# Moving the rounded high half of the FFN hidden activation from GpSimd to ScalarE

A Trainium2 kernel in raw Bass, reviewed for correctness before it was run.

## The reference

~~~python
import numpy as np
import jax
import jax.numpy as jnp
def _softmax(x, axis=-1):
    return jax.nn.softmax(x, axis=axis)
def _gelu(x):
    return jax.nn.gelu(x, approximate=True)
def _silu(x):
    return jax.nn.silu(x)
def _sigmoid(x):
    return jax.nn.sigmoid(x)
def _layernorm(x, axis=-1, eps=1e-05):
    m = jnp.mean(x, axis=axis, keepdims=True)
    v = jnp.var(x, axis=axis, keepdims=True)
    return (x - m) / jnp.sqrt(v + eps)
def _scatter_add(tgt, idx, src, axis=0):
    return tgt.at[idx].add(src)
def _segment_sum(src, seg, n):
    return jax.ops.segment_sum(src, seg, n)
kernel_name = 'mk_macaron_d1_jaxref_r8_d4d0e9'
def setup_inputs(seed: int=0):
    np.random.seed(seed)
    _w = jnp.asarray
    def _L0_attn_setup():
        import jax, jax.numpy as jnp
        import numpy as np
        EPS = 1e-05
        key = jax.random.key(seed)
        ks = jax.random.split(key, 16)
        B, T, D = (8, 256, 128)
        Hh, KD, VD, LR, GLR = (4, 64, 128, 32, 64)
        s = 0.02
        w = lambda k, shape: jax.random.normal(k, shape, jnp.float32) * s
        return {'hidden_states': jax.random.normal(ks[0], (B, T, D), jnp.float32), 'mu_x': w(ks[1], (D,)), 'W_x1': w(ks[2], (5 * LR, D)), 'W_x2': w(ks[3], (D, 5 * LR)), 'x_bias': jnp.zeros((5, D), jnp.float32), 'W_r': w(ks[4], (KD, D)), 'W_k': w(ks[5], (KD, D)), 'W_v': w(ks[6], (VD, D)), 'W_g': w(ks[7], (VD, D)), 'A_w': w(ks[8], (GLR, D)), 'B_w': w(ks[9], (KD, GLR)), 'b_w': jnp.zeros((KD,), jnp.float32), 'bonus': w(ks[10], (Hh, KD // Hh)), 'gn_weight': jnp.ones((VD,), jnp.float32), 'gn_bias': jnp.zeros((VD,), jnp.float32), 'W_o': w(ks[11], (D, VD))}
    _L0_attn_in = _L0_attn_setup()
    def _L0_ffn_setup():
        import jax, jax.numpy as jnp
        import numpy as np
        B, N, C, F, E, K = (2, 256, 128, 512, 8, 2)
        key = jax.random.key(seed)
        k = jax.random.split(key, 6)
        xavier1 = float(np.sqrt(6.0 / (C + F)))
        xavier2 = float(np.sqrt(6.0 / (F + C)))
        return {'x': jax.random.normal(k[0], (B, N, C), dtype=jnp.float32), 'router_w': jax.random.normal(k[1], (E, C), dtype=jnp.float32) * 0.01, 'w1': jax.random.uniform(k[2], (E, F, C), dtype=jnp.float32, minval=-xavier1, maxval=xavier1), 'b1': jnp.zeros((E, F), dtype=jnp.float32), 'w2': jax.random.uniform(k[3], (E, C, F), dtype=jnp.float32, minval=-xavier2, maxval=xavier2), 'b2': jnp.zeros((E, C), dtype=jnp.float32)}
    _L0_ffn_in = _L0_ffn_setup()
    _d = {'L0_attn_hidden_states': _L0_attn_in['hidden_states'], 'L0_attn_mu_x': _L0_attn_in['mu_x'], 'L0_attn_W_x1': _L0_attn_in['W_x1'], 'L0_attn_W_x2': _L0_attn_in['W_x2'], 'L0_attn_x_bias': _L0_attn_in['x_bias'], 'L0_attn_W_r': _L0_attn_in['W_r'], 'L0_attn_W_k': _L0_attn_in['W_k'], 'L0_attn_W_v': _L0_attn_in['W_v'], 'L0_attn_W_g': _L0_attn_in['W_g'], 'L0_attn_A_w': _L0_attn_in['A_w'], 'L0_attn_B_w': _L0_attn_in['B_w'], 'L0_attn_b_w': _L0_attn_in['b_w'], 'L0_attn_bonus': _L0_attn_in['bonus'], 'L0_attn_gn_weight': _L0_attn_in['gn_weight'], 'L0_attn_gn_bias': _L0_attn_in['gn_bias'], 'L0_attn_W_o': _L0_attn_in['W_o'], 'L0_ffn_router_w': _L0_ffn_in['router_w'], 'L0_ffn_w1': _L0_ffn_in['w1'], 'L0_ffn_b1': _L0_ffn_in['b1'], 'L0_ffn_w2': _L0_ffn_in['w2'], 'L0_ffn_b2': _L0_ffn_in['b2']}
    _x0 = _d['L0_attn_hidden_states']
    _d['L0_attn_hidden_states'] = jax.random.normal(jax.random.fold_in(jax.random.key(seed), 1), (2, 1024, 128), dtype=_x0.dtype)
    del _x0
    return _d
def reference(L0_attn_hidden_states, L0_attn_mu_x, L0_attn_W_x1, L0_attn_W_x2, L0_attn_x_bias, L0_attn_W_r, L0_attn_W_k, L0_attn_W_v, L0_attn_W_g, L0_attn_A_w, L0_attn_B_w, L0_attn_b_w, L0_attn_bonus, L0_attn_gn_weight, L0_attn_gn_bias, L0_attn_W_o, L0_ffn_router_w, L0_ffn_w1, L0_ffn_b1, L0_ffn_w2, L0_ffn_b2):
    def _L0_attn_ref(hidden_states, mu_x, W_x1, W_x2, x_bias, W_r, W_k, W_v, W_g, A_w, B_w, b_w, bonus, gn_weight, gn_bias, W_o):
        import jax, jax.numpy as jnp
        import numpy as np
        EPS = 1e-05
        B, T, D = hidden_states.shape
        Hh = bonus.shape[0]
        x = hidden_states
        shifted = jnp.pad(x, ((0, 0), (1, 0), (0, 0)))[:, :T]
        delta = shifted - x
        lr = W_x1.shape[0] // 5
        z = jnp.tanh((x + delta * mu_x) @ W_x1.T).reshape(B, T, 5, lr)
        mus = jnp.einsum('blnr,dnr->blnd', z, W_x2.reshape(D, 5, lr)) + x_bias
        r_mu, w_mu, k_mu, v_mu, g_mu = (mus[:, :, i] for i in range(5))
        r = (x + delta * r_mu) @ W_r.T
        w = jnp.tanh((x + delta * w_mu) @ A_w.T) @ B_w.T + b_w
        k = (x + delta * k_mu) @ W_k.T
        v = (x + delta * v_mu) @ W_v.T
        g = (x + delta * g_mu) @ W_g.T
        K = W_r.shape[0] // Hh
        V = W_v.shape[0] // Hh
        r = r.reshape(B, T, Hh, K)
        k = k.reshape(B, T, Hh, K)
        w = -jnp.exp(w.reshape(B, T, Hh, K))
        v = v.reshape(B, T, Hh, V)
        u = bonus
        def step(S, inp):
            q_t, k_t, v_t, w_t = inp
            kv = k_t[..., :, None] * v_t[..., None, :]
            o_t = jnp.einsum('bhk,bhkv->bhv', q_t, S + u[None, :, :, None] * kv)
            S = jnp.exp(w_t)[..., None] * S + kv
            return (S, o_t)
        S0 = jnp.zeros((B, Hh, K, V), dtype=x.dtype)
        xs = (jnp.swapaxes(r, 0, 1), jnp.swapaxes(k, 0, 1), jnp.swapaxes(v, 0, 1), jnp.swapaxes(w, 0, 1))
        _, o = jax.lax.scan(step, S0, xs)
        o = jnp.swapaxes(o, 0, 1)
        mean = o.mean(-1, keepdims=True)
        var = o.var(-1, keepdims=True)
        o = (o - mean) / jnp.sqrt(var + EPS)
        o = o.reshape(B, T, Hh * V) * gn_weight + gn_bias
        o = o * jax.nn.silu(g)
        return o @ W_o.T
    def _L0_ffn_ref(x, router_w, w1, b1, w2, b2):
        import jax, jax.numpy as jnp
        import numpy as np
        B, N, C, F, E, K = (2, 256, 128, 512, 8, 2)
        Bb, Nn, Cc = x.shape
        x_flat = x.reshape(-1, Cc)
        logits = jnp.einsum('tc,ec->te', x_flat, router_w)
        probs = jax.nn.softmax(logits, axis=-1)
        top_w, top_idx = jax.lax.top_k(probs, K)
        top_w = top_w / (jnp.sum(top_w, axis=-1, keepdims=True) + 1e-09)
        h = jnp.einsum('tc,efc->tef', x_flat, w1) + b1[None]
        h = jax.nn.relu(h)
        y = jnp.einsum('tef,ecf->tec', h, w2) + b2[None]
        sel = jnp.take_along_axis(y, top_idx[:, :, None], axis=1)
        out = jnp.einsum('tkc,tk->tc', sel, top_w)
        return out.reshape(Bb, Nn, Cc)
    x = L0_attn_hidden_states
    x = x + 0.5 * _L0_ffn_ref(_layernorm(x, axis=-1), L0_ffn_router_w, L0_ffn_w1, L0_ffn_b1, L0_ffn_w2, L0_ffn_b2)
    x = x + _L0_attn_ref(_layernorm(x, axis=-1), L0_attn_mu_x, L0_attn_W_x1, L0_attn_W_x2, L0_attn_x_bias, L0_attn_W_r, L0_attn_W_k, L0_attn_W_v, L0_attn_W_g, L0_attn_A_w, L0_attn_B_w, L0_attn_b_w, L0_attn_bonus, L0_attn_gn_weight, L0_attn_gn_bias, L0_attn_W_o)
    x = x + 0.5 * _L0_ffn_ref(_layernorm(x, axis=-1), L0_ffn_router_w, L0_ffn_w1, L0_ffn_b1, L0_ffn_w2, L0_ffn_b2)
    return x
_drawn_inputs = setup_inputs
def setup_inputs(seed=0):
    import zlib
    import numpy as np
    out = dict(_drawn_inputs(seed))
    spreads = {'L0_attn_x_bias': (0.0, 0.379),
     'L0_attn_b_w': (0.0, 0.8),
     'L0_attn_gn_weight': (1.0, 0.6),
     'L0_attn_gn_bias': (0.0, 0.8),
     'L0_ffn_b1': (0.0, 0.1),
     'L0_ffn_b2': (0.0, 0.1)}
    factors = {'L0_attn_mu_x': 8.0,
     'L0_attn_W_x1': 8.0,
     'L0_attn_W_x2': 8.0,
     'L0_attn_A_w': 8.0,
     'L0_attn_B_w': 8.0,
     'L0_attn_bonus': 8.0}
    for name, (base, spread) in spreads.items():
        noise = np.random.default_rng([zlib.crc32(name.encode()), seed]).standard_normal(out[name].shape)
        drawn = base * np.exp(spread * noise) if base else spread * noise
        out[name] = jnp.asarray(drawn.astype(out[name].dtype))
    for name, factor in factors.items():
        out[name] = (out[name] * factor).astype(out[name].dtype)
    return out
~~~

## The kernel before

This version passed the check below.

~~~python
from contextlib import ExitStack
import concourse.bass as bass
from concourse import mybir
ALU = mybir.AluOpType
ACT = mybir.ActivationFunctionType
AX = mybir.AxisListType
F32 = mybir.dt.float32
F32R = mybir.dt.float32r
P = 128
NB = 2
NT = 512
E, FC = 8, 4
STEPS = NB * E
KD, NH, NV = 16, 4, 32
NG, VG = 2, 16
BH = NB * NH
EPS = 1e-5
STAGES = [(0, None), (1, 0), (0, 1), (1, None)]
LN_OF_FFN = [0, 2, 4, 5]
LN_OF_ATT = {0: 1, 1: 3}
H32, HS, TS, QS, SS = 4, 6, 4, 8, 4
C_ID, C_RED, C_CEN, C_AVG, C_BET, C_TIE = 0, 128, 256, 512, 640, 768
C_SEL = C_TIE + 64
C_ALL = C_SEL + VG * P
W_X1, W_X2, W_X2B, W_R, W_K, W_A, W_B = 0, 160, 288, 416, 480, 544, 608
W_V = 672
W_G = W_V + NG * NB * P
W_O = W_G + NG * NB * P
W_RT = W_O + NG * NB * P
W_B1, W_B2 = W_RT + E, W_RT + E + E * FC
W_MU, W_XB = W_B2 + E, W_B2 + E + 1
W_BW, W_U, W_GW, W_GB = W_XB + 5, W_XB + 6, W_XB + 7, W_XB + 7 + NG
W_ALL = W_GB + NG
def program(nc, xT_in, wexp_in, small_in, const_in, out):
    with ExitStack() as ctx:
        def sb(name, shape, dt=F32):
            return ctx.enter_context(nc.sbuf_tensor(name, shape, dt))
        def sem(name):
            return ctx.enter_context(nc.semaphore(name))
        xT = sb("xT", [P, 2, NB, NT])
        pool_a = sb("pool_a", [P, 10 * NT])
        wraw = pool_a[:, 0:4 * NT].rearrange("p (a n) -> p a n", a=2)
        sel_raw = pool_a[:, 4 * NT:8 * NT]
        u = pool_a[:, :].rearrange("p (i b n) -> p i b n", i=5, b=NB)
        kv = pool_a[:, 0:2 * NT].rearrange("p (a n) -> p a n", a=2)
        o = pool_a[:, 2 * NT:4 * NT].rearrange("p (g n) -> p g n", g=NG)
        S = pool_a[:, 4 * NT:4 * NT + SS * (NT + 1)].rearrange("p (a n) -> p a n", a=SS)
        whi = sb("whi", [P, E, 2, FC, P], F32R)
        wlo = sb("wlo", [P, E, 2, FC, P], F32R)
        small = sb("small", [P, W_ALL])
        const = sb("const", [P, C_SEL])
        sel = sb("sel", [P, VG, P], F32R)
        rwh = sb("rwh", [P, 2, E], F32R)
        mv = sb("mv", [P, 8, 2])
        bst = sb("bst", [P, 8, 6])
        std = sb("std", [P, 8])
        rstd = sb("rstd", [P, 8])
        epsc = sb("epsc", [P, 1])
        xnt = sb("xnt", [P, 8, P])
        aw = xnt[:, 0:4, :].rearrange("p a n -> p (a n)")
        quk = xnt[:, 4:8, :].rearrange("p a n -> p (a n)")
        xhi = sb("xhi", [P, NB, NT], F32R)
        xlo = sb("xlo", [P, NB, NT], F32R)
        rt = sb("rt", [P, 8, 8, E])
        rs = sb("rs", [P, 8, 8])
        gate = sb("gate", [P, 8, E])
        G = sb("G", [P, 2, NT])
        h32 = sb("h32", [P, H32, NT])
        hhi = sb("hhi", [P, HS, NT], F32R)
        hlo = sb("hlo", [P, HS, NT], F32R)
        gy = sb("gy", [P, 2, NT])
        xa = sb("xa", [P, NB, NT + 1])
        qs = sb("qs", [P, QS, NT])
        delta, xm, z0, z1 = qs[:, 0:2, :], qs[:, 2:4, :], qs[:, 4:6, :], qs[0:32, 6:8, :]
        mix = h32
        q = sb("q", [P, NT])
        kk = sb("kk", [P, NT])
        dec = sb("dec", [P, NT])
        vhi = sb("vhi", [P, NG, NT], F32R)
        vlo = sb("vlo", [P, NG, NT], F32R)
        sg = sb("sg", [P, NG, NT])
        carry = sb("carry", [P, NV])
        U = [ctx.enter_context(nc.psum_tensor(f"U{i}", [P, NT], F32)) for i in range(3)]
        Y = [ctx.enter_context(nc.psum_tensor(f"Y{i}", [P, NT], F32)) for i in range(2)]
        R = [ctx.enter_context(nc.psum_tensor(f"R{i}", [P, NT], F32)) for i in range(2)]
        OB = ctx.enter_context(nc.psum_tensor("OB", [P, NT], F32))
        MIXB = U + Y + R + [OB]
        ident = const[:, C_ID:C_ID + P]
        tie = const[:, C_TIE:C_TIE + 64].rearrange("p (t e) -> p t e", e=E)
        def w(at, n, rows=slice(0, P)):
            return small[rows, at:at + n]
        x_in, w_in, small_l, const_l, sel_l, out_done = sem("x_in"), [sem("w_in0"), sem("w_in1")], sem("small_in"), sem("const_in"), sem("sel_in"), sem("out_done")
        whi_s, wlo_s, setup = sem("w_hi"), sem("w_lo"), sem("setup")
        ln_src, ln_var, ln_std, ln_nrm, ln_T = (sem(n) for n in ("ln_src", "ln_var", "ln_std", "ln_nrm", "ln_T"))
        xn_hi, xn_lo, xa_rdy = sem("xn_hi"), sem("xn_lo"), sem("xa_rdy")
        lg, lg_sub, p_exp, gates = sem("logits"), sem("logits_sub"), sem("p_exp"), sem("gates")
        up, h_f, h_hi, h_lo = sem("up"), sem("h_f"), sem("h_hi"), sem("h_lo")
        g_T, g_c, down, comb, acc = sem("g_T"), sem("g_c"), sem("down"), sem("comb"), sem("acc")
        dch, pch, ach = sem("dve_chain"), sem("pool_chain"), sem("act_chain")
        xm_r, z_p, z_r, mus, mterm, u_r = sem("xm_r"), sem("z_p"), sem("z_r"), sem("mus"), sem("mterm"), sem("u_r")
        pr, aw_r, wb_r, att_in = sem("proj"), sem("aw_r"), sem("wb_r"), sem("att_in")
        sg_r, quk_r, bet, bv_r, vlo_r, bet_c, sel_r = sem("sg_r"), sem("quk_r"), sem("beta"), sem("bv_r"), sem("vlo_r"), sem("beta_c"), sem("sel_r")
        vb, kv_r, st_r, qs_r, red, o_r = sem("vb"), sem("kv_r"), sem("st_r"), sem("qs_r"), sem("red"), sem("o_r")
        seed, xa_prev, s_zero = sem("seed"), sem("xa_prev"), sem("s_zero")
        cen, sq_r, var_p, sd_r, yo_r, yp, x_att = sem("cen"), sem("sq_r"), sem("var_p"), sem("sd_r"), sem("yo_r"), sem("yp"), sem("x_att")
        block = ctx.enter_context(nc.Block())
        @block.sync
        def _(sp):
            xi = xT_in.rearrange("p (h b n) -> p h b n", h=2, b=NB)
            sp.dma_start(xT[:, 0, :, :], xi[:, 0]).then_inc(x_in, 16)
            sp.dma_start(const[:, :], const_in[:, 0:C_SEL]).then_inc(const_l, 16)
            for e in range(E):
                if e >= 2:
                    sp.wait_ge(whi_s, e - 1)
                    sp.wait_ge(wlo_s, e - 1)
                sp.dma_start(wraw[:, e % 2, :], wexp_in[:, e * 2 * NT:(e + 1) * 2 * NT]).then_inc(w_in[e % 2], 16)
                if e == 1:
                    sp.dma_start(small[:, :], small_in).then_inc(small_l, 16)
            sp.dma_start(sel_raw, const_in[:, C_SEL:C_ALL]).then_inc(sel_l, 16)
            sp.dma_start(xT[:, 1, :, :], xi[:, 1]).then_inc(x_in, 16)
            ov = out.rearrange("p (h b n) -> p h b n", h=2, b=NB)
            for s in (2, 3):
                for b in range(NB):
                    sp.wait_ge(acc, s * STEPS + (b + 1) * E)
                    sp.dma_start(ov[:, s - 2, b], xT[:, s - 2, b, :]).then_inc(out_done, 16)
            sp.wait_ge(out_done, 64)
        @block.tensor
        def _(pe):
            mm = pe.matmul
            def norm(L, half):
                for b in range(NB):
                    for t in range(4):
                        last = pe.transpose(U[b][:, t * P:(t + 1) * P], xT[:, half, b, t * P:(t + 1) * P], ident)
                last.then_inc(ln_src, 1)
                pe.wait_ge(ln_nrm, L + 1)
                for b in range(NB):
                    for t in range(4):
                        last = pe.transpose(R[b][:, t * P:(t + 1) * P], xnt[:, 4 * b + t, :], ident)
                last.then_inc(ln_T, 1)
            def router(s):
                pe.wait_ge(xn_hi, 2 * s + 2)
                pe.wait_ge(xn_lo, 2 * s + 2)
                for b in range(NB):
                    for t in range(4):
                        dst = OB[:, (4 * b + t) * E:(4 * b + t + 1) * E]
                        for n, (x, r) in enumerate(((xlo, 1), (xlo, 0), (xhi, 1), (xhi, 0))):
                            last = mm(dst, x[:, b, t * P:(t + 1) * P], rwh[:, r, :], start=(n == 0), stop=(n == 3))
                last.then_inc(lg, 1)
            def ffn_up(s, i, f):
                b, e = divmod(i, E)
                n = (s * STEPS + i) * FC + f
                if n >= 3:
                    pe.wait_ge(h_f, n - 2)
                dst = U[n % 3][:, :]
                mm(dst, wlo[:, e, 0, f, :], xhi[:, b, :], start=True, stop=False)
                mm(dst, whi[:, e, 0, f, :], xlo[:, b, :], start=False, stop=False)
                mm(dst, whi[:, e, 0, f, :], xhi[:, b, :], start=False, stop=True).then_inc(up, 1)
            def ffn_down(s, i, f):
                b, e = divmod(i, E)
                g = s * STEPS + i
                n = g * FC + f
                if f == 0 and g >= 2:
                    pe.wait_ge(comb, g - 1)
                pe.wait_ge(h_lo, n + 1)
                dst = Y[g % 2][:, :]
                mm(dst, wlo[:, e, 1, f, :], hhi[:, n % HS, :], start=(f == 0), stop=False)
                mm(dst, whi[:, e, 1, f, :], hlo[:, n % HS, :], start=False, stop=False)
                last = mm(dst, whi[:, e, 1, f, :], hhi[:, n % HS, :], start=False, stop=(f == FC - 1))
                last.then_inc(down, 1)
            def gates_out(s, i, bank):
                b, e = divmod(i, E)
                for t in range(4):
                    col = gate[:, 4 * b + t, e:e + 1].to_broadcast([P, P])
                    last = pe.transpose(R[bank][:, t * P:(t + 1) * P], col, ident)
                last.then_inc(g_T, 1)
            def v_spread(h, m, bank):
                g, j = order(m)
                mm(R[bank][:, :], sel[:, j, :], vlo[:, g, :], start=True, stop=False)
                mm(R[bank][:, :], sel[:, j, :], vhi[:, g, :], start=False, stop=True).then_inc(vb, 1)
            def reduce(h, n):
                pe.wait_ge(qs_r, h * NV + 4 * n + 4)
                if n % 4 == 0:
                    pe.wait_ge(o_r, h * NG + n // 4)
                c0 = C_RED + 32 * (n % 4)
                for c in range(4):
                    last = mm(OB[32 * c:32 * c + 32, :], const[:, c0:c0 + 32], qs[:, (4 * n + c) % QS, :],
                              start=(n % 4 == 0), stop=(n % 4 == 3))
                last.then_inc(red, 1)
            def attention_in(h):
                L = LN_OF_ATT[h]
                norm(L, h)
                pe.wait_ge(xm_r, h + 1)
                pe.wait_ge(xa_rdy, 2 * h + 2)
                for b in range(NB):
                    mm(U[b][:, :], w(W_X1, P), xm[:, b, :], start=True, stop=True)
                    mm(Y[b][0:32, :], w(W_X1 + P, 32), xm[:, b, :], start=True, stop=True).then_inc(z_p, 1)
                pe.wait_ge(z_r, 4 * h + 4)
                for n in range(5 * NB):
                    i, b = divmod(n, NB)
                    if n >= 8:
                        pe.wait_ge(mterm, 10 * h + n - 7)
                    lhsT = w(W_X2, P, slice(32 * i, 32 * i + 32)) if i < 4 else w(W_X2B, P, slice(0, 32))
                    rhs = z0[32 * i:32 * i + 32, b, :] if i < 4 else z1[:, b, :]
                    mm(MIXB[n % 8][:, :], lhsT, rhs, start=True, stop=True).then_inc(mus, 1)
                pe.wait_ge(mterm, 10 * h + 10)
                pe.wait_ge(u_r, 10 * h + 10)
                for b in range(NB):
                    hb = slice(64 * b, 64 * b + 64)
                    mm(U[2][hb, :], w(W_A, 64), u[:, 1, b, :], start=True, stop=True)
                    mm(U[0][hb, :], w(W_R, 64), u[:, 0, b, :], start=True, stop=True)
                    last = mm(U[1][hb, :], w(W_K, 64), u[:, 2, b, :], start=True, stop=True)
                last.then_inc(pr, 1)
                for g in range(NG):
                    for b in range(NB):
                        last = mm(Y[g][:, :], w(W_V + (g * NB + b) * P, P), u[:, 3, b, :], start=(b == 0), stop=(b == 1))
                    last.then_inc(pr, 1)
                for g in range(NG):
                    for b in range(NB):
                        last = mm(R[g][:, :], w(W_G + (g * NB + b) * P, P), u[:, 4, b, :], start=(b == 0), stop=(b == 1))
                    last.then_inc(pr, 1)
                pe.wait_ge(aw_r, h + 1)
                for b in range(NB):
                    hb = slice(64 * b, 64 * b + 64)
                    last = mm(OB[hb, :], w(W_B, 64, hb), aw[hb, :], start=True, stop=True)
                last.then_inc(wb_r, 1)
                pe.wait_ge(quk_r, h + 1)
                mm(U[2][:, :], const[:, C_BET:C_BET + P], quk[:, :], start=True, stop=True).then_inc(bet, 1)
            def attention_out(h):
                pe.wait_ge(o_r, NG * (h + 1))
                for g in range(NG):
                    for g2 in range(NG):
                        c0 = C_CEN if g == g2 else C_CEN + P
                        last = mm(U[g][:, :], const[:, c0:c0 + P], o[:, g2, :], start=(g2 == 0), stop=(g2 == 1))
                    last.then_inc(cen, 1)
                pe.wait_ge(sq_r, NG * (h + 1))
                for g in range(NG):
                    last = mm(U[2][:, :], const[:, C_AVG:C_AVG + P], xm[:, g, :], start=(g == 0), stop=(g == 1))
                last.then_inc(var_p, 1)
                pe.wait_ge(yo_r, NG * (h + 1))
                pe.wait_ge(comb, (h + 2) * STEPS)
                for b in range(NB):
                    for g in range(NG):
                        last = mm(Y[b][:, :], w(W_O + (g * NB + b) * P, P), o[:, g, :], start=(g == 0), stop=(g == 1))
                    last.then_inc(yp, 1)
            pe.wait_ge(const_l, 16)
            pe.wait_ge(x_in, 16)
            for s, (half, h) in enumerate(STAGES):
                if s == 1:
                    pe.wait_ge(x_in, 32)
                if h is not None:
                    if h == 0:
                        pe.wait_ge(small_l, 16)
                    pe.wait_ge(acc, s * STEPS)
                    pe.wait_ge(g_c, s * STEPS)
                    attention_in(h)
                    pe.wait_ge(bv_r, NG * (h + 1))
                    pe.wait_ge(att_in, h + 1)
                    pe.wait_ge(sel_r, 1)
                    pe.wait_ge(vlo_r, NG * (h + 1))
                    pe.wait_ge(sg_r, NG * (h + 1))
                if s >= 2:
                    pe.wait_ge(x_att, NB * (s - 1))
                    pe.wait_ge(g_c, s * STEPS)
                norm(LN_OF_FFN[s], half)
                router(s)
                nr = 0
                for i in range(STEPS + 1):
                    for f in range(FC):
                        if i < STEPS:
                            if s == 0:
                                pe.wait_ge(wlo_s, i % E + 1)
                                pe.wait_ge(whi_s, i % E + 1)
                            ffn_up(s, i, f)
                        if i > 0:
                            ffn_down(s, i - 1, f)
                    if i < STEPS:
                        g = s * STEPS + i
                        pe.wait_ge(gates, s + 1)
                        if h is None:
                            if i >= 2:
                                pe.wait_ge(g_c, g - 1)
                            gates_out(s, i, i % 2)
                        else:
                            if i >= 1:
                                pe.wait_ge(kv_r, h * NV + 2 * i - 1)
                            gates_out(s, i, i % 2)
                            if i >= 1:
                                pe.wait_ge(kv_r, h * NV + 2 * i)
                            v_spread(h, 2 * i, (i + 1) % 2)
                            pe.wait_ge(g_c, g + 1)
                            v_spread(h, 2 * i + 1, i % 2)
                            if i >= 3 and i % 2 == 1:
                                reduce(h, (i - 3) // 2)
                if h is not None:
                    reduce(h, 7)
                    attention_out(h)
        @block.scalar
        def _(act):
            def split_w(e):
                act.wait_ge(w_in[e % 2], 16 * (e // 2 + 1))
                act.activation(whi[:, e].rearrange("p a f n -> p (a f n)"), wraw[:, e % 2, :], ACT.Copy).then_inc(whi_s, 1)
            def norm_std(L):
                act.wait_ge(ln_var, L + 1)
                act.activation(std[:, :], mv[:, :, 1], ACT.Sqrt, bias=epsc[:, 0:1]).then_inc(ln_std, 1)
                act.wait_ge(ln_T, L + 1)
            def attention_in(h):
                norm_std(LN_OF_ATT[h])
                for b in range(NB):
                    act.activation(xa[:, b, 1:NT + 1], R[b][:, :], ACT.Copy).then_inc(xa_rdy, 1)
                for b in range(NB):
                    act.wait_ge(z_p, NB * h + b + 1)
                    act.activation(z0[:, b, :], U[b][:, :], ACT.Tanh).then_inc(z_r, 1)
                    act.activation(z1[:, b, :], Y[b][0:32, :], ACT.Tanh).then_inc(z_r, 1)
                act.wait_ge(pr, 5 * h + 1)
                act.activation(aw[:, :], U[2][:, :], ACT.Tanh).then_inc(aw_r, 1)
                act.activation(q[:, :], U[0][:, :], ACT.Copy).then_inc(ach, 1)
                act.activation(kk[:, :], U[1][:, :], ACT.Copy).then_inc(ach, 1)
                for g in range(NG):
                    act.wait_ge(pr, 5 * h + 2 + g)
                    act.activation(vhi[:, g, :], Y[g][:, :], ACT.Copy).then_inc(ach, 1)
                for g in range(NG):
                    act.wait_ge(pr, 5 * h + 4 + g)
                    act.activation(sg[:, g, :], R[g][:, :], ACT.Tanh, scale=0.5).then_inc(ach, 1)
                act.wait_ge(wb_r, h + 1)
                act.activation(dec[:, :], OB[:, :], ACT.Exp, bias=w(W_BW, 1)).then_inc(ach, 1)
                act.wait_ge(ach, 7 * (h + 1))
                act.activation(dec[:, :], dec[:, :], ACT.Exp, scale=-1.0).then_inc(att_in, 1)
                act.wait_ge(bet, h + 1)
                act.activation(aw[:, :], U[2][:, :], ACT.Copy).then_inc(bet_c, 1)
            def attention_out(h):
                for g in range(NG):
                    act.wait_ge(cen, NG * h + g + 1)
                    act.activation(xm[:, g, :], U[g][:, :], ACT.Square).then_inc(sq_r, 1)
                act.wait_ge(var_p, h + 1)
                act.activation(quk[:, :], U[2][:, :], ACT.Sqrt, bias=epsc[:, 0:1]).then_inc(sd_r, 1)
            act.wait_ge(setup, 1)
            split_w(0)
            split_w(1)
            for s, (half, h) in enumerate(STAGES):
                if h is not None:
                    attention_in(h)
                norm_std(LN_OF_FFN[s])
                for b in range(NB):
                    act.activation(xhi[:, b, :], R[b][:, :], ACT.Copy).then_inc(xn_hi, 1)
                act.wait_ge(lg_sub, s + 1)
                act.activation(rt[:, 1].rearrange("p t e -> p (t e)"), rt[:, 0].rearrange("p t e -> p (t e)"), ACT.Exp).then_inc(p_exp, 1)
                for i in range(STEPS):
                    g = s * STEPS + i
                    if s == 0 and i == 0:
                        act.wait_ge(small_l, 16)
                    for f in range(FC):
                        n = g * FC + f
                        e = i % E
                        act.wait_ge(up, n + 1)
                        if n >= H32:
                            act.wait_ge(h_lo, n - H32 + 1)
                        act.activation(h32[:, n % H32, :], U[n % 3][:, :], ACT.Relu,
                                       bias=w(W_B1 + e * FC + f, 1)).then_inc(h_f, 1)
                    act.wait_ge(g_T, g + 1)
                    if g >= 2:
                        act.wait_ge(comb, g - 1)
                    act.activation(G[:, g % 2, :], R[i % 2][:, :], ACT.Copy).then_inc(g_c, 1)
                    if s == 0 and i + 2 < E:
                        split_w(i + 2)
                if h is not None:
                    attention_out(h)
        @block.vector
        def _(dve):
            count = [0]
            def link(ins):
                count[0] += 1
                ins.then_inc(dch, 1)
                dve.wait_ge(dch, count[0])
            def split_w(e):
                dve.wait_ge(w_in[e % 2], 16 * (e // 2 + 1))
                dve.wait_ge(whi_s, e + 1)
                dve.tensor_tensor(wlo[:, e].rearrange("p a f n -> p (a f n)"), wraw[:, e % 2, :],
                                  whi[:, e].rearrange("p a f n -> p (a f n)"), ALU.subtract).then_inc(wlo_s, 1)
            def norm(L):
                dve.wait_ge(ln_src, L + 1)
                for t in range(8):
                    last = dve.bn_stats(bst[:, t, :], U[t // 4][:, t % 4 * P:(t % 4 + 1) * P])
                link(last)
                for t in range(8):
                    last = dve.bn_aggr(mv[:, t, :], bst[:, t, :])
                last.then_inc(ln_var, 1)
                dve.wait_ge(ln_std, L + 1)
                link(dve.reciprocal(rstd[:, :], std[:, :]))
                for t in range(8):
                    last = dve.tensor_scalar(xnt[:, t, :], U[t // 4][:, t % 4 * P:(t % 4 + 1) * P],
                                             mv[:, t, 0:1], rstd[:, t:t + 1], ALU.subtract, ALU.mult)
                last.then_inc(ln_nrm, 1)
            def bc(x):
                return x.rearrange("p (t a) -> p t a", a=1).to_broadcast([P, 8, E])
            def route(s):
                dve.wait_ge(lg, s + 1)
                L = OB[:, 0:8 * E].rearrange("p (t e) -> p t e", e=E)
                link(dve.tensor_reduce(rs[:, 0], L, AX.X, ALU.max))
                dve.tensor_tensor(rt[:, 0], L, bc(rs[:, 0]), ALU.subtract).then_inc(lg_sub, 1)
                dve.wait_ge(p_exp, s + 1)
                link(dve.tensor_reduce(rs[:, 1], rt[:, 1], AX.X, ALU.add))
                link(dve.reciprocal(rs[:, 2], rs[:, 1]))
                link(dve.tensor_tensor(rt[:, 2], rt[:, 1], bc(rs[:, 2]), ALU.mult))
                pp, ch = rt[:, 2], []
                for n in range(2):
                    m = rs[:, 3 + n]
                    link(dve.tensor_reduce(m, pp, AX.X, ALU.max))
                    link(dve.tensor_tensor(rt[:, 3], pp, bc(m), ALU.is_equal))
                    link(dve.tensor_tensor(rt[:, 3], rt[:, 3], tie, ALU.mult))
                    link(dve.tensor_reduce(rs[:, 5], rt[:, 3], AX.X, ALU.max))
                    link(dve.tensor_tensor(rt[:, 4 + n], tie, bc(rs[:, 5]), ALU.is_equal))
                    if n == 0:
                        link(dve.scalar_tensor_tensor(out=flat(rt[:, 6]), in0=flat(rt[:, 4]), scalar=-2.0, in1=flat(pp), op0=ALU.mult, op1=ALU.add))
                        pp = rt[:, 6]
                link(dve.tensor_tensor(rt[:, 7], rt[:, 4], rt[:, 5], ALU.add))
                link(dve.tensor_tensor(rt[:, 3], rt[:, 7], rt[:, 2], ALU.mult))
                link(dve.scalar_tensor_tensor(out=rs[:, 6], in0=rs[:, 3], scalar=1e-9, in1=rs[:, 4], op0=ALU.add, op1=ALU.add))
                link(dve.reciprocal(rs[:, 7], rs[:, 6]))
                link(dve.tensor_scalar(rs[:, 5], rs[:, 7], 0.5, None, ALU.mult))
                dve.tensor_tensor(gate[:, :, :], rt[:, 3], bc(rs[:, 5]), ALU.mult).then_inc(gates, 1)
            def flat(x):
                return x.rearrange("p t e -> p (t e)")
            def combine(s, i):
                g = s * STEPS + i
                dve.wait_ge(down, (g + 1) * FC)
                dve.wait_ge(g_c, g + 1)
                if g >= 2:
                    dve.wait_ge(acc, g - 1)
                dve.scalar_tensor_tensor(out=gy[:, g % 2, :], in0=Y[g % 2][:, :], scalar=w(W_B2 + i % E, 1),
                                         in1=G[:, g % 2, :], op0=ALU.add, op1=ALU.mult).then_inc(comb, 1)
            def attention_in(h):
                norm(LN_OF_ATT[h])
                dve.wait_ge(xa_rdy, 2 * h + 2)
                if h == 0:
                    link(dve.memset(xa[:, :, 0:1], 0.0))
                link(dve.tensor_tensor(delta[:, :, :], xa[:, :, 0:NT], xa[:, :, 1:NT + 1], ALU.subtract))
                dve.scalar_tensor_tensor(out=xm[:, :, :], in0=delta[:, :, :], scalar=w(W_MU, 1),
                                         in1=xa[:, :, 1:NT + 1], op0=ALU.mult, op1=ALU.add).then_inc(xm_r, 1)
                for n in range(10):
                    i, b = divmod(n, NB)
                    dve.wait_ge(mus, 10 * h + n + 1)
                    if n >= TS:
                        dve.wait_ge(u_r, 10 * h + n - TS + 1)
                    dve.scalar_tensor_tensor(out=mix[:, n % TS, :], in0=MIXB[n % 8][:, :], scalar=w(W_XB + i, 1),
                                             in1=delta[:, b, :], op0=ALU.add, op1=ALU.mult).then_inc(mterm, 1)
                dve.wait_ge(ach, 7 * h + 2)
                dve.scalar_tensor_tensor(out=quk[:, :], in0=q[:, :], scalar=w(W_U, 1), in1=kk[:, :],
                                         op0=ALU.mult, op1=ALU.mult).then_inc(quk_r, 1)
                for g in range(NG):
                    dve.wait_ge(ach, 7 * h + 3 + g)
                    dve.tensor_tensor(vlo[:, g, :], Y[g][:, :], vhi[:, g, :], ALU.subtract).then_inc(vlo_r, 1)
                for g in range(NG):
                    dve.wait_ge(ach, 7 * h + 5 + g)
                    dve.scalar_tensor_tensor(out=sg[:, g, :], in0=sg[:, g, :], scalar=1.0, in1=R[g][:, :],
                                             op0=ALU.add, op1=ALU.mult).then_inc(sg_r, 1)
                dve.wait_ge(bet_c, h + 1)
                for g in range(NG):
                    dve.tensor_tensor(o[:, g, :], Y[g][:, :], aw, ALU.mult).then_inc(bv_r, 1)
                if h == 0:
                    dve.memset(S[:, :, 0:1], 0.0).then_inc(s_zero, 1)
            def scan(h, m):
                n = h * NV + m
                dve.wait_ge(vb, n + 1)
                if n >= 2:
                    dve.wait_ge(st_r, n - 1)
                dve.tensor_tensor(kv[:, n % 2, :], R[v_bank(m)][:, :], kk[:, :], ALU.mult).then_inc(kv_r, 1)
                if n >= SS:
                    dve.wait_ge(qs_r, n - SS + 1)
                init = 0.0
                if h == 1:
                    dve.wait_ge(seed, m + 1)
                    init = carry[:, m:m + 1]
                dve.wait_ge(kv_r, n + 1)
                dve.tensor_tensor_scan(S[:, n % SS, 1:NT + 1], dec[:, :], kv[:, n % 2, :], init,
                                       ALU.mult, ALU.add).then_inc(st_r, 1)
            def take_o(h, g):
                dve.wait_ge(red, h * 8 + 4 * g + 4)
                dve.tensor_tensor(o[:, g, :], OB[:, :], o[:, g, :], ALU.add).then_inc(o_r, 1)
            def attention_out(h):
                dve.wait_ge(sd_r, h + 1)
                link(dve.reciprocal(aw[:, :], quk[:, :]))
                for g in range(NG):
                    link(dve.tensor_tensor(z0[:, g, :], U[g][:, :], aw[:, :], ALU.mult))
                    link(dve.tensor_scalar(z0[:, g, :], z0[:, g, :], w(W_GW + g, 1), w(W_GB + g, 1), ALU.mult, ALU.add))
                    dve.scalar_tensor_tensor(out=o[:, g, :], in0=z0[:, g, :], scalar=0.5, in1=sg[:, g, :],
                                             op0=ALU.mult, op1=ALU.mult).then_inc(yo_r, 1)
                for b in range(NB):
                    dve.wait_ge(yp, NB * h + b + 1)
                    dve.tensor_tensor(xT[:, h, b, :], Y[b][:, :], xT[:, h, b, :], ALU.add).then_inc(x_att, 1)
            dve.memset(epsc[:, :], EPS).then_inc(setup, 1)
            dve.wait_ge(const_l, 16)
            for s, (half, h) in enumerate(STAGES):
                if h is not None:
                    attention_in(h)
                if s == 0:
                    split_w(0)
                norm(LN_OF_FFN[s])
                if s == 0:
                    split_w(1)
                    dve.wait_ge(small_l, 16)
                    link(dve.tensor_copy(rwh[:, 0, :], w(W_RT, E)))
                    link(dve.tensor_tensor(rwh[:, 1, :], w(W_RT, E), rwh[:, 0, :], ALU.subtract))
                for b in range(NB):
                    dve.wait_ge(xn_hi, 2 * s + b + 1)
                    dve.tensor_tensor(xlo[:, b, :], R[b][:, :], xhi[:, b, :], ALU.subtract).then_inc(xn_lo, 1)
                route(s)
                for i in range(STEPS):
                    for f in range(FC):
                        n = (s * STEPS + i) * FC + f
                        dve.wait_ge(h_hi, n + 1)
                        if n >= HS:
                            dve.wait_ge(down, n - HS + 1)
                        dve.tensor_tensor(hlo[:, n % HS, :], h32[:, n % H32, :], hhi[:, n % HS, :], ALU.subtract).then_inc(h_lo, 1)
                    if s == 0 and i + 2 < E:
                        split_w(i + 2)
                    if s == 0 and i == E:
                        dve.wait_ge(sel_l, 16)
                        dve.tensor_copy(sel[:, :, :].rearrange("p j n -> p (j n)"), sel_raw).then_inc(sel_r, 1)
                    if i >= 1:
                        combine(s, i - 1)
                    if h is not None:
                        if i >= 1:
                            scan(h, 2 * i - 2)
                            scan(h, 2 * i - 1)
                        if i == 10:
                            take_o(h, 0)
                if h is not None:
                    scan(h, 2 * STEPS - 2)
                    scan(h, 2 * STEPS - 1)
                combine(s, STEPS - 1)
                if h is not None:
                    take_o(h, 1)
                    attention_out(h)
        @block.gpsimd
        def _(pool):
            def split_h(s, i):
                for f in range(FC):
                    n = (s * STEPS + i) * FC + f
                    pool.wait_ge(h_f, n + 1)
                    if n >= HS:
                        pool.wait_ge(down, n - HS + 1)
                    pool.tensor_copy(hhi[:, n % HS, :], h32[:, n % H32, :]).then_inc(h_hi, 1)
            def add_y(s, half, i):
                b, g = i // E, s * STEPS + i
                pool.wait_ge(comb, g + 1)
                if g >= 1:
                    pool.wait_ge(acc, g)
                pool.tensor_tensor(xT[:, half, b, :], xT[:, half, b, :], gy[:, g % 2, :], ALU.add).then_inc(acc, 1)
            def read_state(h, m):
                n = h * NV + m
                pool.wait_ge(st_r, n + 1)
                if n >= QS:
                    pool.wait_ge(red, (n - QS) // 4 + 1)
                pool.tensor_tensor(qs[:, n % QS, :], q[:, :], S[:, n % SS, 0:NT], ALU.mult).then_inc(qs_r, 1)
                if h == 0:
                    pool.tensor_copy(carry[:, m:m + 1], S[:, n % SS, NT:NT + 1]).then_inc(pch, 1)
            def seed_state(m):
                n = NV + m
                pool.wait_ge(pch, m + 1)
                pool.wait_ge(qs_r, n - SS + 1)
                pool.tensor_copy(S[:, n % SS, 0:1], carry[:, m:m + 1]).then_inc(seed, 1)
            for s, (half, h) in enumerate(STAGES):
                if h is not None:
                    for n in range(10):
                        i, b = divmod(n, NB)
                        pool.wait_ge(mterm, 10 * h + n + 1)
                        pool.tensor_tensor(u[:, i, b, :], mix[:, n % TS, :], xa[:, b, 1:NT + 1], ALU.add).then_inc(u_r, 1)
                    if h == 0:
                        pool.wait_ge(u_r, 10)
                        pool.tensor_copy(xa[:, :, 0:1], xa[:, :, NT:NT + 1]).then_inc(xa_prev, 1)
                if h == 0:
                    pool.wait_ge(s_zero, 1)
                if h == 1:
                    pool.wait_ge(bv_r, 2 * NG)
                    for m in range(2):
                        seed_state(m)
                for i in range(STEPS):
                    split_h(s, i)
                    if i >= 1:
                        if h is not None:
                            for m in (2 * i - 2, 2 * i - 1):
                                read_state(h, m)
                                if h == 1 and m + 2 < NV:
                                    seed_state(m + 2)
                        add_y(s, half, i - 1)
                if h is not None:
                    for m in (2 * STEPS - 2, 2 * STEPS - 1):
                        read_state(h, m)
                add_y(s, half, STEPS - 1)
def order(m):
    g, r = divmod(m, VG)
    n, c = divmod(r, 4)
    return g, 4 * c + n
def v_bank(m):
    i, r = divmod(m, 2)
    return (i + 1) % 2 if r == 0 else i % 2
def lay_out(d):
    import numpy as np
    f = np.float32
    x = np.asarray(d["L0_attn_hidden_states"])
    xT = np.ascontiguousarray(x.reshape(NB, 2, NT, P).transpose(3, 1, 0, 2).reshape(P, 2 * NB * NT))
    w1, w2 = np.asarray(d["L0_ffn_w1"]), np.asarray(d["L0_ffn_w2"])
    wexp = np.zeros((P, E, 2, FC, P), f)
    wexp[:, :, 0] = w1.reshape(E, FC, P, P).transpose(3, 0, 1, 2)
    wexp[:, :, 1] = w2.reshape(E, P, FC, P).transpose(3, 0, 2, 1)
    s = np.zeros((P, W_ALL), f)
    g = {k[8:]: np.asarray(v) for k, v in d.items() if k.startswith("L0_attn_")}
    s[:, W_X1:W_X1 + 160] = g["W_x1"].T
    x2 = g["W_x2"].reshape(P, 5, 32).transpose(1, 2, 0)
    s[:, W_X2:W_X2 + P] = x2[:4].reshape(P, P)
    s[0:32, W_X2B:W_X2B + P] = x2[4]
    s[:, W_R:W_R + 64] = g["W_r"].T
    s[:, W_K:W_K + 64] = g["W_k"].T
    s[:, W_A:W_A + 64] = g["A_w"].T
    s[0:64, W_B:W_B + 64] = s[64:128, W_B:W_B + 64] = g["B_w"].T
    for at, name in ((W_V, "W_v"), (W_G, "W_g")):
        v = s[:, at:at + NG * NB * P].reshape(P, NG, NB, VG, NB, NH)
        src = g[name].reshape(NH, NG, VG, P).transpose(3, 1, 2, 0)
        for b in range(NB):
            v[:, :, b, :, b, :] = src
        s[:, at:at + NG * NB * P] = v.reshape(P, -1)
    v = np.zeros((VG, NB, NH, NG, NB, P), f)
    src = g["W_o"].reshape(P, NH, NG, VG).transpose(3, 1, 2, 0)
    for b in range(NB):
        v[:, b, :, :, b, :] = src
    s[:, W_O:W_O + NG * NB * P] = v.reshape(P, -1)
    s[:, W_RT:W_RT + E] = np.asarray(d["L0_ffn_router_w"]).T
    s[:, W_B1:W_B1 + E * FC] = np.asarray(d["L0_ffn_b1"]).reshape(E * FC, P).T
    s[:, W_B2:W_B2 + E] = np.asarray(d["L0_ffn_b2"]).T
    s[:, W_MU] = g["mu_x"]
    s[:, W_XB:W_XB + 5] = g["x_bias"].T
    s[:, W_BW] = np.tile(g["b_w"], NB)
    s[:, W_U] = np.tile(g["bonus"].reshape(-1), NB)
    for at, name in ((W_GW, "gn_weight"), (W_GB, "gn_bias")):
        src = g[name].reshape(NH, NG, VG).transpose(2, 0, 1)
        s[:, at:at + NG] = np.broadcast_to(src[:, None], (VG, NB, NH, NG)).reshape(P, NG)
    c = np.zeros((P, C_ALL), f)
    eye = np.eye(P, dtype=f)
    c[:, C_ID:C_ID + P] = eye
    bh_v, v_of = np.arange(P) % BH, np.arange(P) // BH
    bh_k = np.arange(P) // KD
    for j in range(VG):
        c[:, C_SEL + j * P:C_SEL + (j + 1) * P] = (v_of[:, None] == j) & (bh_v[:, None] == bh_k[None, :])
    for n in range(4):
        cols = np.arange(32)
        c[:, C_RED + 32 * n:C_RED + 32 * n + 32] = (cols[None, :] // BH == n) & (cols[None, :] % BH == bh_k[:, None])
    same = (bh_v[:, None] == bh_v[None, :]).astype(f) / NV
    c[:, C_CEN:C_CEN + P] = eye - same
    c[:, C_CEN + P:C_CEN + 2 * P] = -same
    c[:, C_AVG:C_AVG + P] = same
    c[:, C_BET:C_BET + P] = bh_k[:, None] == bh_v[None, :]
    c[:, C_TIE:C_TIE + 64] = np.tile(E - np.arange(E), 8)[None, :]
    return {"xT_dram": xT, "wexp_dram": wexp.reshape(P, -1), "small_dram": s, "const_dram": c}
def kernel(**inputs):
    import numpy as np
    import concourse.bacc as bacc
    from concourse.bass_utils import run_bass_kernel_spmd as run
    arrays = lay_out(inputs)
    nc = bacc.Bacc("TRN2", target_bir_lowering=False, num_devices=1)
    args = [nc.dram_tensor(n, a.shape, F32, kind="ExternalInput").ap() for n, a in arrays.items()]
    out = nc.dram_tensor("out_dram", (P, 2 * NB * NT), F32, kind="ExternalOutput").ap()
    program(nc, *args, out)
    r = run(nc, [arrays], core_ids=[0])
    y = r.results[0]["out_dram"].reshape(P, 2, NB, NT)
    return np.ascontiguousarray(y.transpose(2, 1, 3, 0).reshape(NB, 2 * NT, P))
~~~

## The change

The FFN splits each hidden tile into a float32r high part `hhi` and a residual `hlo`. GpSimd used to make `hhi` by copying `h32`. Now ScalarE runs the Relu twice from the same PSUM bank, once into `h32` and once into `hhi`, and signals both with one `h_f`. The semaphore `h_hi` and the pass `split_h` disappear, which takes a hop out of the chain from ScalarE to VectorE and frees GpSimd for the state reads and the residual adds.

~~~diff
--- before.py
+++ after.py
@@ -93,9 +93,9 @@
         whi_s, wlo_s, setup = sem("w_hi"), sem("w_lo"), sem("setup")
         ln_src, ln_var, ln_std, ln_nrm, ln_T = (sem(n) for n in ("ln_src", "ln_var", "ln_std", "ln_nrm", "ln_T"))
         xn_hi, xn_lo, xa_rdy = sem("xn_hi"), sem("xn_lo"), sem("xa_rdy")
         lg, lg_sub, p_exp, gates = sem("logits"), sem("logits_sub"), sem("p_exp"), sem("gates")
-        up, h_f, h_hi, h_lo = sem("up"), sem("h_f"), sem("h_hi"), sem("h_lo")
+        up, h_f, h_lo = sem("up"), sem("h_f"), sem("h_lo")
         g_T, g_c, down, comb, acc = sem("g_T"), sem("g_c"), sem("down"), sem("comb"), sem("acc")
         dch, pch, ach = sem("dve_chain"), sem("pool_chain"), sem("act_chain")
         xm_r, z_p, z_r, mus, mterm, u_r = sem("xm_r"), sem("z_p"), sem("z_r"), sem("mus"), sem("mterm"), sem("u_r")
         pr, aw_r, wb_r, att_in = sem("proj"), sem("aw_r"), sem("wb_r"), sem("att_in")
@@ -353,9 +353,12 @@
                         e = i % E
                         act.wait_ge(up, n + 1)
                         if n >= H32:
                             act.wait_ge(h_lo, n - H32 + 1)
-                        act.activation(h32[:, n % H32, :], U[n % 3][:, :], ACT.Relu,
+                        if n >= HS:
+                            act.wait_ge(down, n - HS + 1)
+                        act.activation(h32[:, n % H32, :], U[n % 3][:, :], ACT.Relu, bias=w(W_B1 + e * FC + f, 1))
+                        act.activation(hhi[:, n % HS, :], U[n % 3][:, :], ACT.Relu,
                                        bias=w(W_B1 + e * FC + f, 1)).then_inc(h_f, 1)
                     act.wait_ge(g_T, g + 1)
                     if g >= 2:
                         act.wait_ge(comb, g - 1)
@@ -506,9 +509,9 @@
                 route(s)
                 for i in range(STEPS):
                     for f in range(FC):
                         n = (s * STEPS + i) * FC + f
-                        dve.wait_ge(h_hi, n + 1)
+                        dve.wait_ge(h_f, n + 1)
                         if n >= HS:
                             dve.wait_ge(down, n - HS + 1)
                         dve.tensor_tensor(hlo[:, n % HS, :], h32[:, n % H32, :], hhi[:, n % HS, :], ALU.subtract).then_inc(h_lo, 1)
                     if s == 0 and i + 2 < E:
@@ -532,15 +535,8 @@
                     take_o(h, 1)
                     attention_out(h)
         @block.gpsimd
         def _(pool):
-            def split_h(s, i):
-                for f in range(FC):
-                    n = (s * STEPS + i) * FC + f
-                    pool.wait_ge(h_f, n + 1)
-                    if n >= HS:
-                        pool.wait_ge(down, n - HS + 1)
-                    pool.tensor_copy(hhi[:, n % HS, :], h32[:, n % H32, :]).then_inc(h_hi, 1)
             def add_y(s, half, i):
                 b, g = i // E, s * STEPS + i
                 pool.wait_ge(comb, g + 1)
                 if g >= 1:
@@ -574,9 +570,8 @@
                     pool.wait_ge(bv_r, 2 * NG)
                     for m in range(2):
                         seed_state(m)
                 for i in range(STEPS):
-                    split_h(s, i)
                     if i >= 1:
                         if h is not None:
                             for m in (2 * i - 2, 2 * i - 1):
                                 read_state(h, m)
~~~

## The check

The check is the build for the chip, then a run in the instruction-level simulator with its race detector on. The run must end, and the outputs must be finite and agree with the reference within bounds. The ways it can end:

A. it passes
B. a data race: two accesses to the same memory (SBUF, PSUM or DRAM) that nothing orders, a PSUM bank conflict among them
C. a semaphore race: a wait that different increments can meet, or an increment or clear that is not ordered with a wait and can change what the wait sees
D. deadlock or hang: instructions wait on each other for ever, whether the build finds the cycle, the simulator stops, or the run times out
E. NaN or inf turns up in an output or on the way
F. wrong values: finite, but they differ from the reference by more than the check allows
G. a read of memory that was never written or still holds another tile's data, or an access out of bounds
H. the build refuses the kernel: no space, an operand or instruction that the hardware rules do not allow, or a check of the builder such as low-precision accumulation
I. the chip stops the program with an error

## The review, before the run

**New producer of `hhi`.** Both activations read `U[n % 3]` after `act.wait_ge(up, n + 1)`. The second carries `h_f`, so in-order completion covers `h32` too, the same idiom as `last.then_inc` in `norm`. PE reuses the bank only after `pe.wait_ge(h_f, n - 2)`. Safe.

**Reuse of `hhi`, 6 slots.** PE's read of tile n-6 is closed by `act.wait_ge(down, n - HS + 1)`. VectorE's read of it is closed by `act.wait_ge(h_lo, n - H32 + 1)`, which covers n-4. Safe.

**Reuse of `h32`, 4 slots.** VectorE is now the only FFN reader, and the `h_lo` wait covers it. Its alias `mix` is read by GpSimd into `u`. PE waits for `u_r` before the projections, and ScalarE's next FFN write follows those. Safe.

**PE reading `hhi`.** ScalarE `h_f`, then VectorE `h_lo`, then `pe.wait_ge(h_lo, n + 1)`. Safe.

**Deadlock.** PE issues up(n-2), down(n-6), up(n-1), down(n-5), up(n). ScalarE's wait for down(n-6) therefore looks backwards in PE order. No cycle with `g_T`, `g_c`, `comb`, or the weight loads of stage 0.

**Numerics.** Same Relu, bias and float32r rounding on write. `xhi` and `vhi` are already made this way. `hlo` still subtracts the stored `hhi`.

**What `h_hi` ordered besides `hhi`.** It was also an edge from GpSimd to VectorE in every step. `split_h(s, i)` stood after the state reads of GpSimd's step i-1, so VectorE's `hlo` of step i knew that all of them had finished. That edge is gone, so each GpSimd access that VectorE later overwrites needs another one.

- `gy`: `dve.wait_ge(acc, g - 1)`. Safe.
- `xa` column 0: GpSimd's copy precedes its later `qs_r` and `acc` increments. Safe.
- `qs`: waits on `red` and `st_r`. Safe.
- `S`, 4 slots: doubtful.

In the h = 0 stage `read_state` makes two reads of a slot. The multiply increments `qs_r`. Then `pool.tensor_copy(carry[:, m:m + 1], S[:, n % SS, NT:NT + 1])` increments only `pch`, which VectorE never waits for. The scan that overwrites the slot at `S[:, n % SS, 1:NT + 1]`, column NT included, waits for `qs_r` at n - SS + 1. That proves the multiply of n-4, not the carry copy behind it.

Inside the loop, `acc` happens to cover this. At step i VectorE first runs `combine(s, i - 1)`, which waits for the add of step i-3. GpSimd issues that add after state reads 2i-6 and 2i-5, exactly the ones that scans 2i-2 and 2i-1 need.

After the loop the order differs: scans 30 and 31 run before `combine(s, STEPS - 1)`. In stage 1 the last `acc` wait is in combine(14), with g = 30, so acc >= 29. That proves the add of step 12, which follows state reads 24 and 25.

Scan 30 writes slot 2 and waits for `qs_r` >= 27, which is multiply 26. Carry copy 26 reads column 512 of slot 2 and is the next GpSimd instruction. Scan 31 and carry copy 27 stand the same way on slot 3.

`vb` gives no edge: the two `v_spread` calls of PE step 15 precede `reduce(h, 6)`, and the previous reduce proves only `qs_r` >= 24. `down`, `h_f`, `g_c` and `st_r` bring no newer news from GpSimd. Before the change, `split_h` of step 15 followed reads 26 and 27, and VectorE waited for it.

In real time the copy almost surely finishes first, so values would likely be right. A detector that judges by ordering should still report VectorE's write against GpSimd's read. The stage with h = 1 makes no carry copy, and seeds touch only column 0.

Least trusted: the two scans after the loop in stage 1, against the carry copies of m = 26 and 27.

Chances: A 9%, B 84%, C 1%, D 2%, E 0.5%, F 1.5%, G 0.5%, H 1%, I 0.5%.

Forecast: B

## The result

The version failed with a data race.

~~~text
RaceCondition: Single-core race (core 0)
WRITE(pool_a) without proper synchronization with prior op READ(pool_a) which is Pool instruction #99, but this WRITE is only synchronized with Pool instructions through #98.
Prior Instruction I-7089 :  PL TensorCopy out=[dt.float32@carry_set+26:[[32, 128], [1, 1]]] in=[dt.float32@pool_a_set+3586:[[5120, 128], [1, 1]]]  update:S[pool_chain]++1
Current Instruction I-5866 : DVE TensorScalarPtr wait:S[kv_r]>=31 out=[dt.float32@pool_a_set+3075:[[5120, 128], [1, 512]]] in=[dt.float32@dec_set:[[512, 128], [1, 512]], 0, dt.float32@pool_a_set:[[5120, 128], [1, 512]]] op0=AluOpType.mult reverse0=False op1=AluOpType.add reverse1=False apply_transpose=False is_tensor_scalar_addr=False is_scalar_tensor_tensor=True is_tensor_tensor_scan=True negate_second_output=False  update:S[st_r]++1
~~~

## The repair

A later version passed the same check. Against the failing version:

~~~diff
--- before.py
+++ after.py
@@ -547,9 +547,9 @@
                 pool.wait_ge(st_r, n + 1)
                 if n >= QS:
                     pool.wait_ge(red, (n - QS) // 4 + 1)
-                pool.tensor_tensor(qs[:, n % QS, :], q[:, :], S[:, n % SS, 0:NT], ALU.mult).then_inc(qs_r, 1)
                 if h == 0:
                     pool.tensor_copy(carry[:, m:m + 1], S[:, n % SS, NT:NT + 1]).then_inc(pch, 1)
+                pool.tensor_tensor(qs[:, n % QS, :], q[:, :], S[:, n % SS, 0:NT], ALU.mult).then_inc(qs_r, 1)
             def seed_state(m):
                 n = NV + m
                 pool.wait_ge(pch, m + 1)
~~~

## Why

**What the message names.** `carry_set+26` is the carry copy of m = 26 in the h = 0 stage. `S` starts at 4 * 512 = 2048 in `pool_a`, and each slot has 513 columns. Slot 2 therefore starts at 3074, and its column NT is 3586, the address that the copy reads.

The writer starts at 3075, which is column 1 of slot 2, and covers 512 columns, so it ends at 3586. Its `wait:S[kv_r]>=31` gives n + 1 = 31, and its initial value is an immediate. It is scan 30 of the h = 0 stage, and 30 % SS = 2.

**Why nothing orders them.** Before overwriting the slot, the scan waits with `dve.wait_ge(qs_r, n - SS + 1)`, that is `qs_r` >= 27. The 27th increment comes from multiply 26. In `read_state` the carry copy stands directly after that multiply and increments only `pch`. VectorE never waits for `pch`. This is the message's "synchronized with Pool instructions through #98" against a read at #99.

**Why it passed before.** The short wait was already there. It was covered by `dve.wait_ge(h_hi, n + 1)`. GpSimd ran `split_h(s, 15)` after loop step 14, which holds state reads 26 and 27 with their copies. VectorE waited for those splits before its `hlo` tiles of step 15, hence before scans 30 and 31. The change deletes `split_h` and waits for `h_f`, which ScalarE increments, so that edge disappears.

**Why it shows at scan 30.** Inside the loop, `dve.wait_ge(acc, g - 1)` still covers the copies. `combine(s, i - 1)` at step i proves the add of step i-3. That add follows reads 2i-6 and 2i-5, the ones that scans 2i-2 and 2i-1 need.

The last such wait before the scans after the loop is in `combine(s, 14)`. There g = 30, so `acc` >= 29. That proves the add of step 12, which follows reads 24 and 25. Copies 26 and 27 are left uncovered. By the code, scan 31 stands in the same way against copy 27; the tool stopped at the first pair.

**The repair.** It moves the multiply, with its `.then_inc(qs_r, 1)`, below the carry copy. `qs_r` >= 27 now comes from the last read of the slot, and the copy precedes it on GpSimd. The same holds for every m, so scan 31 is cured too.

This is a cure, not a silencing. The semaphore that VectorE already waits for now means that both reads are over. The Trainium skill's "GPSIMD Engine Reference" supports this for hardware: each core finishes its share of one instruction before it starts the next, and an instruction completes only when all eight cores have. The diff holds nothing else. As that version passed, this check sees no further fault in the change.

**Not settled.** The failing run stopped at the report, so it does not show whether `carry` would have held wrong values.

## On a chip

It could do harm: if scan 30 overtakes the copy, `carry[:, 26:27]` takes the end state of series 30 instead of series 26, and the h = 1 stage starts from a wrong seed. The Trainium skill's "SBUF — State Buffer" says that a VectorE instruction with two SBUF inputs, as this scan has in `dec` and `kv`, blocks a GpSimd read for its whole length once it starts first, so a copy that loses the port would read column NT after the overwrite. How often the scan would get ahead is not run.

## The review in hindsight

The forecast was right, and the review named the pair that the tool reported: scan 30 against carry copy 26 on slot 2. The deciding step was to ask what `h_hi` ordered besides `hhi`, and then to go through GpSimd accesses that VectorE later overwrites. Counting `acc` separately for the scans after the loop isolated the two uncovered copies.

One sentence was stronger than its support: "In real time the copy almost surely finishes first, so values would likely be right." It rested on the copy being the next GpSimd instruction. When `qs_r` is the last of the scan's waits to be met, the scan is released once all eight cores have completed multiply 26, while each core goes on to the copy as soon as its own share of the multiply is done. That favours the copy, but nothing guarantees that it starts first. The scan reads `dec` and `kv` from SBUF, so if it did start first, the shared port could hold the copy back until the scan is over. The code and the port rule show that the outcome depends on timing, and no run settled which way it goes.

## What to carry to other kernels

When a semaphore or a hand-off between two engines is removed, list everything the old wait proved about the other engine's earlier instructions, not only the buffer it was named for. If a slot has several readers on one compute engine, check that the release increment stands on the last of them, because an earlier increment says nothing of what follows it. This does not extend in general to DMAs issued from one engine, whose completions need not come in the order of their issue. Count the ordering again for the work after a loop: here a wait inside the loop covered every trip, and the two scans after it were left without cover.
